# A change to a kernel

A Trainium2 kernel in Tile for eight cores. Each change is traced through the code before it is run; then its result is given, and at the end why.

## The inputs

From the reference program:

~~~python
kernel_name = 'mk_cond_seq_d1_seqx_r2_440f1b'
~~~

The reference program's inputs, by name, type and shape, before any split over the cores:

~~~text
x: bfloat16 [8, 512, 576]
cond_1152: bfloat16 [8, 576]
L0_cond_qkv_w: bfloat16 [576, 1728]
L0_cond_qkv_b: bfloat16 [1728]
L0_cond_out_w: bfloat16 [576, 576]
L0_cond_out_b: bfloat16 [576]
L0_cond_w1: bfloat16 [576, 2304]
L0_cond_b1: bfloat16 [2304]
L0_cond_w2: bfloat16 [2304, 576]
L0_cond_b2: bfloat16 [576]
L0_cond_ada_w: bfloat16 [576, 3456]
L0_cond_ada_b: bfloat16 [3456]
~~~

## The kernel

This version passes the check below.

~~~python
from concourse import bass, mybir
from concourse.masks import make_identity
from concourse.libnrt import PhysicalAddress
from concourse.replica_groups import get_dma_mask_from_physical, logical_to_physical_core_id
BF = mybir.dt.bfloat16
F32 = mybir.dt.float32
ACT = mybir.ActivationFunctionType
ALU = mybir.AluOpType
B, T, D, H, HD, E = 8, 512, 576, 16, 36, 4
F = E * D
EPS = 1e-6
KC = [(112 * i, 112) for i in range(4)] + [(448, 128)]
NT = T // 128
NM = F // 128
def input_shard_spec():
    ax = ("core_a", "core_b", "hbm")
    return {"x": (ax, None, None), "cond_1152": (ax, None)}
def kernel(tc, ins, outs):
    nc = tc.nc
    x, c = ins["x"], ins["cond_1152"]
    qkv_w, qkv_b = ins["L0_cond_qkv_w"], ins["L0_cond_qkv_b"]
    out_w, out_b = ins["L0_cond_out_w"], ins["L0_cond_out_b"]
    w1, b1 = ins["L0_cond_w1"], ins["L0_cond_b1"]
    w2, b2 = ins["L0_cond_w2"], ins["L0_cond_b2"]
    ada_w, ada_b = ins["L0_cond_ada_w"], ins["L0_cond_ada_b"]
    out = outs[0]
    def row_ap(src, offset, dims):
        a = src[:].copy()
        return bass.AP(tensor=a.tensor, offset=a.offset + offset, ap=[list(d) for d in dims])
    with (
        tc.sbuf_pool(name="w", bufs=1) as wp,
        tc.sbuf_pool(name="act", bufs=1) as ap_,
        tc.sbuf_pool(name="p", bufs=2) as pp,
        tc.sbuf_pool(name="tmp", bufs=2) as tp,
        tc.psum_pool(name="ps_s", bufs=2) as pss,
        tc.psum_pool(name="ps_p", bufs=4) as psp,
    ):
        vecs = wp.tile([64, 128], BF, name="vecs")
        nc.vector.memset(vecs[:], 0.0)
        xt = wp.tile([128, NT, D], BF, name="xt")
        ada01 = wp.tile([128, 5, 2 * D], BF, name="ada01")
        ada25 = wp.tile([128, 5, 4 * D], BF, name="ada25", tag="big")
        wqkv = wp.tile([128, 5, 3 * D], BF, name="wqkv", tag="wqkv")
        wo = wp.tile([128, 5, D], BF, name="wo")
        w1s = wp.tile([128, 5, F], BF, name="w1s")
        w2s = wp.tile([128, NM, D], BF, name="w2s")
        bc = wp.tile([128, 4, D], BF, name="bc")
        def load_kc(dst, src, c0, c1, eng, d0=None):
            e0 = c0 if d0 is None else d0
            e1 = e0 + c1 - c0
            eng.dma_start(out=dst[:112, 0:4, e0:e1], in_=src[0:448, c0:c1].rearrange("(k p) c -> p k c", p=112))
            eng.dma_start(out=dst[:, 4, e0:e1], in_=src[448:576, c0:c1])
        nc.sync.dma_start(out=xt[:], in_=x[0].rearrange("(p t) d -> p t d", t=NT))
        nc.scalar.dma_start(out=vecs[54:59, :], in_=row_ap(c, 0, [(112, 5), (1, 128)]))
        nc.scalar.dma_start(out=vecs[0:5, :], in_=row_ap(qkv_b, 0, [(108, 5), (1, 128)]))
        nc.scalar.dma_start(out=vecs[5:10, :], in_=row_ap(qkv_b, D, [(108, 5), (1, 128)]))
        nc.scalar.dma_start(out=vecs[10:11, :], in_=row_ap(qkv_b, 540, [(D, 1), (D, 2), (1, 64)]))
        nc.scalar.dma_start(out=vecs[11:16, :], in_=row_ap(qkv_b, 2 * D, [(112, 5), (1, 128)]))
        nc.scalar.dma_start(out=vecs[16:34, :], in_=row_ap(b1, 0, [(128, NM), (1, 128)]))
        for n, m in enumerate((0, 1, 3, 4)):
            nc.scalar.dma_start(out=vecs[34 + 5 * n : 39 + 5 * n, :], in_=row_ap(ada_b, m * D, [(112, 5), (1, 128)]))
        load_kc(ada01, ada_w, 0, 2 * D, nc.sync)
        for j in range(3):
            load_kc(wqkv, qkv_w, j * D, (j + 1) * D, nc.sync)
        load_kc(ada25, ada_w, 2 * D, 6 * D, nc.sync, 0)
        load_kc(wo, out_w, 0, D, nc.sync)
        for n, (src, o) in enumerate(((ada_b, 2 * D), (ada_b, 5 * D), (out_b, 0), (b2, 0))):
            nc.sync.dma_start(out=bc[:, n, :], in_=row_ap(src, o, [(0, 128), (1, D)]))
        load_kc(w1s, w1, 0, F, nc.sync)
        nc.sync.dma_start(out=w2s[:], in_=w2[:, :].rearrange("(k p) c -> p k c", p=128))
        identf = wp.tile([128, 128], F32, name="identf")
        make_identity(nc, identf[:])
        ident = wp.tile([128, 128], BF, name="ident")
        nc.vector.tensor_copy(ident[:], identf[:])
        mask = wp.tile([128, 3], F32, name="mask")
        for g in range(3):
            nc.vector.reduce_sum(mask[:, g : g + 1], identf[:, 36 * g : 36 * g + 36], axis=mybir.AxisListType.X)
        epsb = wp.tile([128, 1], F32, name="epsb")
        nc.vector.memset(epsb[:], EPS)
        nc.scalar.preload_act_table_set("natural_log_exp_and_others")
        vT_ps = psp.tile([128, 64], BF, name="vT_ps", tag="p")
        nc.tensor.transpose(vT_ps[:], vecs[:], ident[:64, :64])
        vT = wp.tile([128, 64], F32, name="vT")
        nc.vector.tensor_copy(vT[:], vT_ps[:])
        cT = vT[:, 54:59]
        sig = wp.tile([128, 5], F32, name="sig")
        nc.scalar.activation(sig[:], cT, ACT.Exp, scale=-1.0)
        nc.vector.tensor_scalar_add(sig[:], sig[:], 1.0)
        nc.vector.reciprocal(sig[:], sig[:])
        sc = wp.tile([128, 5], BF, name="sc")
        nc.vector.tensor_mul(sc[:], sig[:], cT)
        scb = wp.tile([128, 5, 128], BF, name="scb")
        nc.vector.tensor_copy(scb[:], sc[:].unsqueeze(2).broadcast_to([128, 5, 128]))
        def mods_col(name, pair, vrow):
            ps = psp.tile([128, 10], F32, name=name + "_ps", tag="p")
            first = True
            for kk, (k0, kn) in enumerate(KC):
                for n, m in enumerate(pair):
                    for ci, (c0, _) in enumerate(KC):
                        src = ada01 if m < 2 else ada25
                        col = (m if m < 2 else m - 2) * D + c0
                        nc.tensor.matmul(
                            ps[:, n * 5 + ci : n * 5 + ci + 1],
                            src[:kn, kk, col : col + 128],
                            sc[:kn, kk : kk + 1],
                            start=first,
                            stop=kk == 4,
                            skip_group_check=True,
                        )
                        first = False
            r = wp.tile([128, 10], F32, name=name)
            nc.vector.tensor_add(r[:], ps[:], vT[:, vrow : vrow + 10])
            nc.vector.tensor_scalar_add(r[:, 5:10], r[:, 5:10], 1.0)
            return r
        def mods_bc(name, m, brow):
            r = wp.tile([128, D], F32, name=name)
            for hf in range(2):
                ps = psp.tile([128, 288], F32, name=name + "_ps", tag="p")
                for kk, (k0, kn) in enumerate(KC):
                    col = (m - 2) * D + hf * 288
                    nc.tensor.matmul(ps[:], scb[:kn, kk, :], ada25[:kn, kk, col : col + 288], start=kk == 0, stop=kk == 4)
                nc.vector.tensor_add(r[:, hf * 288 : hf * 288 + 288], ps[:], bc[:, brow, hf * 288 : hf * 288 + 288])
            return r
        m01 = mods_col("m01", (0, 1), 34)
        def layer_norm(src, t, name):
            st = tp.tile([128, 2, 6], F32, name=name + "_st")
            for hf in range(2):
                nc.vector.bn_stats(st[:, hf, :], src[:, hf * 288 : hf * 288 + 288])
            mv = tp.tile([128, 2], F32, name=name + "_mv")
            nc.vector.bn_aggr(mv[:], st[:])
            lv = tp.tile([128, 1], F32, name=name + "_lv")
            nc.scalar.activation(lv[:], mv[:, 1:2], ACT.Ln, bias=epsb[:])
            rs = tp.tile([128, 1], F32, name=name + "_rs")
            nc.scalar.activation(rs[:], lv[:], ACT.Exp, scale=-0.5)
            xn = ap_.tile([128, D], BF, name=f"{name}_xn{t}", tag=f"xn{t}")
            nc.vector.tensor_scalar(xn[:], src, mv[:, 0:1], rs[:], ALU.subtract, ALU.mult)
            return xn
        def to_dT(xns, dst, evac):
            for kk, (k0, kn) in enumerate(KC):
                ps = psp.tile([128, T], BF, name="tps", tag="p")
                for t in range(NT):
                    nc.tensor.transpose(ps[:kn, t * 128 : t * 128 + 128], xns[t][:, k0 : k0 + kn], ident[:])
                evac(kk, kn, dst[:kn, kk, :], ps[:kn, :])
        xns = [layer_norm(xt[:, t, :], t, "ln1") for t in range(NT)]
        yT = ap_.tile([128, 5, T], BF, name="yT", tag="yT")
        def evac1(kk, kn, dst, ps):
            nc.vector.tensor_scalar(dst, ps, m01[:kn, 5 + kk : 6 + kk], m01[:kn, kk : kk + 1], ALU.mult, ALU.add)
        to_dT(xns, yT, evac1)
        qT = ap_.tile([128, 6, T], BF, name="qT", tag="qT")
        kTm = ap_.tile([128, H, T], BF, name="kTm", tag="kTm")
        nc.gpsimd.memset(kTm[:, 15, :], 0.0)
        V = ap_.tile([128, NT, H, HD + 1], BF, name="V", tag="V")
        nc.gpsimd.memset(V[:, :, :, HD : HD + 1], 1.0)
        w16 = wp.tile([128, 5, 128], BF, name="w16")
        nc.gpsimd.memset(w16[:], 0.0)
        for n in range(2):
            nc.gpsimd.tensor_copy(w16[:112, 0:4, 64 * n : 64 * n + 36], wqkv[:112, 0:4, n * D + 540 : n * D + 576])
            nc.gpsimd.tensor_copy(w16[:, 4, 64 * n : 64 * n + 36], wqkv[:, 4, n * D + 540 : n * D + 576])
        def proj(lhs_of):
            ps = psp.tile([128, T], F32, name="proj", tag="p")
            for kk, (k0, kn) in enumerate(KC):
                nc.tensor.matmul(ps[:], lhs_of(kk, kn), yT[:kn, kk, :], start=kk == 0, stop=kk == 4)
            return ps
        def qk_tile(i):
            if i < 5:
                ps = proj(lambda kk, kn: wqkv[:kn, kk, 108 * i : 108 * i + 128])
                nc.vector.tensor_scalar_add(qT[:, i, :], ps[:], vT[:, i : i + 1])
                ps = proj(lambda kk, kn: wqkv[:kn, kk, D + 108 * i : D + 108 * i + 128])
                kf = tp.tile([128, T], BF, name="kf")
                nc.vector.tensor_scalar_add(kf[:], ps[:], vT[:, 5 + i : 6 + i])
                for g in range(3):
                    nc.gpsimd.tensor_scalar_mul(kTm[:, 3 * i + g, :], kf[:], mask[:, g : g + 1])
            else:
                ps = proj(lambda kk, kn: w16[:kn, kk, :])
                nc.vector.tensor_scalar_add(qT[:, 5, :], ps[:], vT[:, 10:11])
                nc.vector.tensor_scalar_add(kTm[0:36, 15, :], ps[64:100, :], vT[64:100, 10:11])
        def v_tile(t):
            for hf in range(2):
                ps = psp.tile([128, 288], F32, name="vps", tag="p")
                for kk, (k0, kn) in enumerate(KC):
                    c0 = 2 * D + hf * 288
                    nc.tensor.matmul(ps[:], yT[:kn, kk, t * 128 : t * 128 + 128], wqkv[:kn, kk, c0 : c0 + 288], start=kk == 0, stop=kk == 4)
                nc.vector.tensor_copy(V[:, t, 8 * hf : 8 * hf + 8, 0:HD], ps[:].rearrange("p (h d) -> p h d", d=HD))
        attn = ap_.tile([128, NT, H, HD], BF, name="attn")
        def scores(u):
            P = pp.tile([128, NT, 2, T], BF, name="P")
            for kt in range(NT):
                s = pss.tile([128, 2, T], F32, name="s")
                for hh in range(2):
                    h = 2 * u + hh
                    nc.tensor.matmul(s[:, hh, :], kTm[:, h, kt * 128 : kt * 128 + 128], qT[:, h // 3, :], start=True, stop=True)
                nc.scalar.activation(P[:, kt], s[:], ACT.Exp, scale=1.0 / 6.0)
            return P
        def pv(u, P):
            o = psp.tile([128, NT, 2, HD + 1], F32, name="o", tag="p")
            for hh in range(2):
                for qt in range(NT):
                    for kt in range(NT):
                        nc.tensor.matmul(o[:, qt, hh, :], P[:, kt, hh, qt * 128 : qt * 128 + 128], V[:, kt, 2 * u + hh, :], start=kt == 0, stop=kt == 3)
            rz = tp.tile([128, NT, 2, 1], F32, name="rz")
            nc.vector.reciprocal(rz[:], o[:, :, :, HD : HD + 1])
            nc.vector.tensor_mul(attn[:, :, 2 * u : 2 * u + 2, :], o[:, :, :, 0:HD], rz[:].broadcast_to([128, NT, 2, HD]))
        qk_tile(0)
        Ps = {0: scores(0)}
        for t in range(NT):
            v_tile(t)
        need = {1: 1, 3: 2, 4: 3, 6: 4, 7: 5}
        m2 = m34 = m5 = None
        for u in range(1, 8):
            if u in need:
                qk_tile(need[u])
            Ps[u] = scores(u)
            pv(u - 1, Ps.pop(u - 1))
            if u == 4:
                m34 = mods_col("m34", (3, 4), 44)
            if u == 5:
                m2 = mods_bc("m2", 2, 0)
            if u == 6:
                m5 = mods_bc("m5", 5, 1)
        pv(7, Ps.pop(7))
        xb = ap_.tile([128, NT, D], F32, name="xb")
        bo2 = wp.tile([128, D], F32, name="bo2")
        nc.gpsimd.tensor_mul(bo2[:], m2[:], bc[:, 2, :])
        b2m = wp.tile([128, D], F32, name="b2m")
        nc.gpsimd.tensor_mul(b2m[:], m5[:], bc[:, 3, :])
        for t in range(NT):
            nc.gpsimd.tensor_add(xb[:, t, :], xt[:, t, :], bo2[:])
        aT = ap_.tile([128, 5, T], BF, name="aT", tag="qT")
        atn = attn[:].rearrange("p t h d -> p t (h d)")
        def evac2(kk, kn, dst, ps):
            nc.vector.tensor_scalar_add(dst, ps, vT[:kn, 11 + kk : 12 + kk])
        to_dT([atn[:, t, :] for t in range(NT)], aT, evac2)
        x2 = ap_.tile([128, NT, D], F32, name="x2")
        xn2 = []
        for t in range(NT):
            for hf in range(2):
                ps = psp.tile([128, 288], F32, name="ops", tag="p")
                sl = slice(hf * 288, hf * 288 + 288)
                for kk, (k0, kn) in enumerate(KC):
                    nc.tensor.matmul(ps[:], aT[:kn, kk, t * 128 : t * 128 + 128], wo[:kn, kk, sl], start=kk == 0, stop=kk == 4)
                nc.vector.tensor_mul(x2[:, t, sl], ps[:], m2[:, sl])
            nc.vector.tensor_add(x2[:, t, :], x2[:, t, :], xb[:, t, :])
            xn2.append(layer_norm(x2[:, t, :], t, "ln2"))
            nc.gpsimd.tensor_add(xb[:, t, :], x2[:, t, :], b2m[:])
        y2T = ap_.tile([128, 5, T], BF, name="y2T", tag="yT")
        def evac3(kk, kn, dst, ps):
            nc.vector.tensor_scalar(dst, ps, m34[:kn, 5 + kk : 6 + kk], m34[:kn, kk : kk + 1], ALU.mult, ALU.add)
        to_dT(xn2, y2T, evac3)
        hT = wp.tile([128, NM, T], BF, name="hT", tag="big")
        for mt in range(NM):
            ps = psp.tile([128, T], F32, name="hps", tag="p")
            for kk, (k0, kn) in enumerate(KC):
                nc.tensor.matmul(ps[:], w1s[:kn, kk, mt * 128 : mt * 128 + 128], y2T[:kn, kk, :], start=kk == 0, stop=kk == 4)
            nc.scalar.activation(hT[:, mt, :], ps[:], ACT.Gelu_apprx_tanh, bias=vT[:, 16 + mt : 17 + mt])
        fin = ap_.tile([128, NT, D], BF, name="fin", tag="V")
        rA = wp.tile([128, 2, 7, D], BF, name="rA", tag="wqkv")
        rB = ap_.tile([128, 2, 7, D], BF, name="rB", tag="kTm")
        nc.gpsimd.memset(rA[:], 0.0)
        nc.gpsimd.memset(rB[:], 0.0)
        recv = [rA[:, 0], rA[:, 1], rB[:, 0], rB[:, 1]]
        for t in range(NT):
            f = tp.tile([128, D], F32, name="f")
            for hf in range(2):
                sl = slice(hf * 288, hf * 288 + 288)
                ps = psp.tile([128, 288], F32, name="fps", tag="p")
                for mt in range(NM):
                    nc.tensor.matmul(ps[:], hT[:, mt, t * 128 : t * 128 + 128], w2s[:, mt, sl], start=mt == 0, stop=mt == NM - 1)
                nc.vector.tensor_mul(f[:, sl], ps[:], m5[:, sl])
            nc.vector.tensor_add(fin[:, t, :], f[:], xb[:, t, :])
        ov = out.rearrange("b (p t) d -> b p t d", t=NT)
        nc.sync.dma_start(out=ov[0], in_=fin[:])
        with tc.collective(replica_groups=[list(range(8))], shared_outs=[rA[:], rB[:]], sems=NT) as cc:
            for arm in tc.SwitchCoreId([mybir.EngineType.Pool], n=128):
                r = arm.logical % 8
                tgt = PhysicalAddress.from_phys(logical_to_physical_core_id(arm.logical - r), arm.pa.node_id)
                if r:
                    mask_ = get_dma_mask_from_physical(arm.pa.phys, tgt.phys)
                    for t in range(NT):
                        cc.remote_dma(recv[t][:, r - 1, :], fin[:, t, :], remote_sem=cc.sems[t], pid=tgt.pnc, routing_id=tgt.rid, dma_engine_mask=mask_)
                else:
                    cc.wait_entry_barrier(synchronizes=[])
                    for t in range(NT):
                        n = 0
                        for s in range(1, 8):
                            sp = logical_to_physical_core_id(arm.logical + s)
                            n += bin(get_dma_mask_from_physical(sp, arm.pa.phys)).count("1")
                        cc.wait_inc(cc.sems[t], n, acquire=[recv[t]])
        for t in range(NT):
            nc.sync.dma_start(out=ov[1:8, :, t, :].rearrange("b p d -> p b d"), in_=recv[t])
~~~

## The check

Each version is built for the chip and then run in the instruction-level simulator with its race detector on. The run must end, and the outputs must be finite and agree with the reference within bounds. A version can fail by a data race, a semaphore race, a deadlock, NaN or inf, wrong values, a read of memory that it has not written, or a refusal by the build. The simulator fills memory that was never written with NaN and refuses most reads of bytes that still belong to an earlier tile. Tile gives a tile its slot at its first write; tiles of one tag take their slots in the order in which the code first writes them, while other ready work may be reordered; a deadlock over slots is found when the kernel is built. The race detector takes semaphore waits and drains, with what follows from them, as order. Queue order serves between TensorE's matmuls and transposes, except in the row-tile case below; on another engine it does not order a compute instruction's write after an earlier compute instruction's read, whatever the distance. It also counts as data races, when nothing orders them, two engines on one PSUM bank and 32-partition quadrant, reads included; two matmuls from different row tiles of one tiling mode into one bank and quadrant; and two Pool instructions in which different Q7 cores both read or both write the same 16 partitions, the cores being counted from each operand's start partition. A wait on an engine's compute instruction covers its earlier compute instructions. Most reads of SBUF or PSUM bytes last written under another tensor's name are refused, padding included.

## Change 1, to the kernel above

~~~diff
--- before.py
+++ after.py
@@ -4,6 +4,8 @@
 from concourse.replica_groups import get_dma_mask_from_physical, logical_to_physical_core_id
 BF = mybir.dt.bfloat16
 F32 = mybir.dt.float32
+I32 = mybir.dt.int32
+AX = mybir.AxisListType.X
 ACT = mybir.ActivationFunctionType
 ALU = mybir.AluOpType
 B, T, D, H, HD, E = 8, 512, 576, 16, 36, 4
@@ -12,6 +14,7 @@
 KC = [(112 * i, 112) for i in range(4)] + [(448, 128)]
 NT = T // 128
 NM = F // 128
+LIMIT = 70.0 * 6.0
 def input_shard_spec():
     ax = ("core_a", "core_b", "hbm")
     return {"x": (ax, None, None), "cond_1152": (ax, None)}
@@ -30,12 +33,12 @@
     with (
         tc.sbuf_pool(name="w", bufs=1) as wp,
         tc.sbuf_pool(name="act", bufs=1) as ap_,
-        tc.sbuf_pool(name="p", bufs=2) as pp,
+        tc.sbuf_pool(name="p", bufs=3) as pp,
         tc.sbuf_pool(name="tmp", bufs=2) as tp,
         tc.psum_pool(name="ps_s", bufs=2) as pss,
         tc.psum_pool(name="ps_p", bufs=4) as psp,
     ):
-        vecs = wp.tile([64, 128], BF, name="vecs")
+        vecs = wp.tile([96, 128], BF, name="vecs")
         nc.vector.memset(vecs[:], 0.0)
         xt = wp.tile([128, NT, D], BF, name="xt")
         ada01 = wp.tile([128, 5, 2 * D], BF, name="ada01")
@@ -51,38 +54,40 @@
             eng.dma_start(out=dst[:112, 0:4, e0:e1], in_=src[0:448, c0:c1].rearrange("(k p) c -> p k c", p=112))
             eng.dma_start(out=dst[:, 4, e0:e1], in_=src[448:576, c0:c1])
         nc.sync.dma_start(out=xt[:], in_=x[0].rearrange("(p t) d -> p t d", t=NT))
-        nc.scalar.dma_start(out=vecs[54:59, :], in_=row_ap(c, 0, [(112, 5), (1, 128)]))
-        nc.scalar.dma_start(out=vecs[0:5, :], in_=row_ap(qkv_b, 0, [(108, 5), (1, 128)]))
-        nc.scalar.dma_start(out=vecs[5:10, :], in_=row_ap(qkv_b, D, [(108, 5), (1, 128)]))
-        nc.scalar.dma_start(out=vecs[10:11, :], in_=row_ap(qkv_b, 540, [(D, 1), (D, 2), (1, 64)]))
-        nc.scalar.dma_start(out=vecs[11:16, :], in_=row_ap(qkv_b, 2 * D, [(112, 5), (1, 128)]))
-        nc.scalar.dma_start(out=vecs[16:34, :], in_=row_ap(b1, 0, [(128, NM), (1, 128)]))
-        for n, m in enumerate((0, 1, 3, 4)):
-            nc.scalar.dma_start(out=vecs[34 + 5 * n : 39 + 5 * n, :], in_=row_ap(ada_b, m * D, [(112, 5), (1, 128)]))
+        nc.scalar.dma_start(out=vecs[64:69, :], in_=row_ap(c, 0, [(112, 5), (1, 128)]))
+        nc.scalar.dma_start(out=vecs[34:64, :], in_=row_ap(ada_b, 0, [(D, 6), (112, 5), (1, 128)]))
         load_kc(ada01, ada_w, 0, 2 * D, nc.sync)
+        nc.scalar.dma_start(out=vecs[0:10, 0:108], in_=row_ap(qkv_b, 0, [(D, 2), (108, 5), (1, 108)]))
+        for n in range(2):
+            nc.gpsimd.dma_start(out=vecs[10:11, 64 * n : 64 * n + 36], in_=row_ap(qkv_b, n * D + 540, [(36, 1), (1, 36)]))
+        nc.gpsimd.dma_start(out=vecs[11:16, :], in_=row_ap(qkv_b, 2 * D, [(112, 5), (1, 128)]))
+        nc.gpsimd.dma_start(out=vecs[16:34, :], in_=row_ap(b1, 0, [(128, NM), (1, 128)]))
         for j in range(3):
             load_kc(wqkv, qkv_w, j * D, (j + 1) * D, nc.sync)
         load_kc(ada25, ada_w, 2 * D, 6 * D, nc.sync, 0)
-        load_kc(wo, out_w, 0, D, nc.sync)
         for n, (src, o) in enumerate(((ada_b, 2 * D), (ada_b, 5 * D), (out_b, 0), (b2, 0))):
             nc.sync.dma_start(out=bc[:, n, :], in_=row_ap(src, o, [(0, 128), (1, D)]))
+        load_kc(wo, out_w, 0, D, nc.sync)
+        nc.sync.dma_start(out=w2s[:], in_=w2[:, :].rearrange("(k p) c -> p k c", p=128))
         load_kc(w1s, w1, 0, F, nc.sync)
-        nc.sync.dma_start(out=w2s[:], in_=w2[:, :].rearrange("(k p) c -> p k c", p=128))
         identf = wp.tile([128, 128], F32, name="identf")
         make_identity(nc, identf[:])
         ident = wp.tile([128, 128], BF, name="ident")
         nc.vector.tensor_copy(ident[:], identf[:])
-        mask = wp.tile([128, 3], F32, name="mask")
+        mask = wp.tile([128, 4], F32, name="mask")
         for g in range(3):
-            nc.vector.reduce_sum(mask[:, g : g + 1], identf[:, 36 * g : 36 * g + 36], axis=mybir.AxisListType.X)
-        epsb = wp.tile([128, 1], F32, name="epsb")
-        nc.vector.memset(epsb[:], EPS)
+            nc.vector.reduce_sum(mask[:, g : g + 1], identf[:, 36 * g : 36 * g + 36], axis=AX)
+        nc.vector.reduce_sum(mask[:, 3:4], identf[:, 0:108], axis=AX)
+        ones = wp.tile([128, 1], F32, name="ones")
+        nc.gpsimd.memset(ones[:], 1.0)
+        nhalf = wp.tile([128, 1], F32, name="nhalf")
+        nc.gpsimd.memset(nhalf[:], -0.5)
         nc.scalar.preload_act_table_set("natural_log_exp_and_others")
-        vT_ps = psp.tile([128, 64], BF, name="vT_ps", tag="p")
-        nc.tensor.transpose(vT_ps[:], vecs[:], ident[:64, :64])
-        vT = wp.tile([128, 64], F32, name="vT")
+        vT_ps = psp.tile([128, 96], BF, name="vT_ps", tag="p")
+        nc.tensor.transpose(vT_ps[:], vecs[:], ident[:96, :96])
+        vT = wp.tile([128, 96], F32, name="vT")
         nc.vector.tensor_copy(vT[:], vT_ps[:])
-        cT = vT[:, 54:59]
+        cT = vT[:, 64:69]
         sig = wp.tile([128, 5], F32, name="sig")
         nc.scalar.activation(sig[:], cT, ACT.Exp, scale=-1.0)
         nc.vector.tensor_scalar_add(sig[:], sig[:], 1.0)
@@ -91,7 +96,7 @@
         nc.vector.tensor_mul(sc[:], sig[:], cT)
         scb = wp.tile([128, 5, 128], BF, name="scb")
         nc.vector.tensor_copy(scb[:], sc[:].unsqueeze(2).broadcast_to([128, 5, 128]))
-        def mods_col(name, pair, vrow):
+        def mods_col(name, pair):
             ps = psp.tile([128, 10], F32, name=name + "_ps", tag="p")
             first = True
             for kk, (k0, kn) in enumerate(KC):
@@ -109,6 +114,7 @@
                         )
                         first = False
             r = wp.tile([128, 10], F32, name=name)
+            vrow = 34 + 5 * pair[0]
             nc.vector.tensor_add(r[:], ps[:], vT[:, vrow : vrow + 10])
             nc.vector.tensor_scalar_add(r[:, 5:10], r[:, 5:10], 1.0)
             return r
@@ -121,36 +127,43 @@
                     nc.tensor.matmul(ps[:], scb[:kn, kk, :], ada25[:kn, kk, col : col + 288], start=kk == 0, stop=kk == 4)
                 nc.vector.tensor_add(r[:, hf * 288 : hf * 288 + 288], ps[:], bc[:, brow, hf * 288 : hf * 288 + 288])
             return r
-        m01 = mods_col("m01", (0, 1), 34)
+        m01 = mods_col("m01", (0, 1))
         def layer_norm(src, t, name):
             st = tp.tile([128, 2, 6], F32, name=name + "_st")
             for hf in range(2):
                 nc.vector.bn_stats(st[:, hf, :], src[:, hf * 288 : hf * 288 + 288])
             mv = tp.tile([128, 2], F32, name=name + "_mv")
             nc.vector.bn_aggr(mv[:], st[:])
-            lv = tp.tile([128, 1], F32, name=name + "_lv")
-            nc.scalar.activation(lv[:], mv[:, 1:2], ACT.Ln, bias=epsb[:])
             rs = tp.tile([128, 1], F32, name=name + "_rs")
-            nc.scalar.activation(rs[:], lv[:], ACT.Exp, scale=-0.5)
+            nc.gpsimd.tensor_scalar_add(rs[:], mv[:, 1:2], EPS)
+            nc.gpsimd.tensor_tensor(rs[:], rs[:], nhalf[:], ALU.pow)
             xn = ap_.tile([128, D], BF, name=f"{name}_xn{t}", tag=f"xn{t}")
             nc.vector.tensor_scalar(xn[:], src, mv[:, 0:1], rs[:], ALU.subtract, ALU.mult)
             return xn
-        def to_dT(xns, dst, evac):
+        def affine(eng, dst, src, mul, add):
+            if eng == 0:
+                nc.vector.tensor_scalar(dst, src, mul, add, ALU.mult, ALU.add)
+            else:
+                nc.scalar.activation(dst, src, ACT.Identity, bias=add, scale=mul)
+        def to_dT(xns, dst, t0, evac):
+            w = 128 * len(xns)
             for kk, (k0, kn) in enumerate(KC):
-                ps = psp.tile([128, T], BF, name="tps", tag="p")
-                for t in range(NT):
-                    nc.tensor.transpose(ps[:kn, t * 128 : t * 128 + 128], xns[t][:, k0 : k0 + kn], ident[:])
-                evac(kk, kn, dst[:kn, kk, :], ps[:kn, :])
+                ps = psp.tile([128, w], BF, name="tps", tag="p")
+                for t, xn in enumerate(xns):
+                    nc.tensor.transpose(ps[:kn, t * 128 : t * 128 + 128], xn[:, k0 : k0 + kn], ident[:])
+                evac(kk, kn, dst[:kn, kk, t0 * 128 : t0 * 128 + w], ps[:kn, :])
         xns = [layer_norm(xt[:, t, :], t, "ln1") for t in range(NT)]
         yT = ap_.tile([128, 5, T], BF, name="yT", tag="yT")
-        def evac1(kk, kn, dst, ps):
-            nc.vector.tensor_scalar(dst, ps, m01[:kn, 5 + kk : 6 + kk], m01[:kn, kk : kk + 1], ALU.mult, ALU.add)
-        to_dT(xns, yT, evac1)
+        to_dT(xns, yT, 0, lambda kk, kn, dst, ps: affine(kk % 2, dst, ps, m01[:kn, 5 + kk : 6 + kk], m01[:kn, kk : kk + 1]))
         qT = ap_.tile([128, 6, T], BF, name="qT", tag="qT")
         kTm = ap_.tile([128, H, T], BF, name="kTm", tag="kTm")
         nc.gpsimd.memset(kTm[:, 15, :], 0.0)
+        nc.gpsimd.tensor_scalar_add(kTm[:, 15, :], kTm[:, 15, :], identf[:, 108:109])
         V = ap_.tile([128, NT, H, HD + 1], BF, name="V", tag="V")
         nc.gpsimd.memset(V[:, :, :, HD : HD + 1], 1.0)
+        qam = wp.tile([128, 6], F32, name="qam")
+        kam = wp.tile([128, 6], F32, name="kam")
+        nc.vector.memset(kam[:], 0.0)
         w16 = wp.tile([128, 5, 128], BF, name="w16")
         nc.gpsimd.memset(w16[:], 0.0)
         for n in range(2):
@@ -161,116 +174,157 @@
             for kk, (k0, kn) in enumerate(KC):
                 nc.tensor.matmul(ps[:], lhs_of(kk, kn), yT[:kn, kk, :], start=kk == 0, stop=kk == 4)
             return ps
+        def absmax(dst, src):
+            nc.vector.tensor_reduce(dst, src, AX, ALU.max, apply_absolute_value=True)
         def qk_tile(i):
             if i < 5:
                 ps = proj(lambda kk, kn: wqkv[:kn, kk, 108 * i : 108 * i + 128])
-                nc.vector.tensor_scalar_add(qT[:, i, :], ps[:], vT[:, i : i + 1])
+                nc.scalar.activation(qT[:, i, :], ps[:], ACT.Identity, bias=vT[:, i : i + 1], scale=mask[:, 3:4])
+                absmax(qam[:, i : i + 1], qT[:, i, :])
                 ps = proj(lambda kk, kn: wqkv[:kn, kk, D + 108 * i : D + 108 * i + 128])
                 kf = tp.tile([128, T], BF, name="kf")
-                nc.vector.tensor_scalar_add(kf[:], ps[:], vT[:, 5 + i : 6 + i])
+                nc.scalar.activation(kf[:], ps[:], ACT.Identity, bias=vT[:, 5 + i : 6 + i])
                 for g in range(3):
-                    nc.gpsimd.tensor_scalar_mul(kTm[:, 3 * i + g, :], kf[:], mask[:, g : g + 1])
+                    nc.vector.tensor_scalar(kTm[:, 3 * i + g, :], kf[:], mask[:, g : g + 1], identf[:, 108 + g : 109 + g], ALU.mult, ALU.add)
+                absmax(kam[:, i : i + 1], kf[:])
             else:
                 ps = proj(lambda kk, kn: w16[:kn, kk, :])
-                nc.vector.tensor_scalar_add(qT[:, 5, :], ps[:], vT[:, 10:11])
+                nc.scalar.activation(qT[:, 5, :], ps[:], ACT.Identity, bias=vT[:, 10:11])
+                absmax(qam[:, 5:6], qT[:, 5, :])
                 nc.vector.tensor_scalar_add(kTm[0:36, 15, :], ps[64:100, :], vT[64:100, 10:11])
+                absmax(kam[0:36, 5:6], kTm[0:36, 15, :])
         def v_tile(t):
             for hf in range(2):
                 ps = psp.tile([128, 288], F32, name="vps", tag="p")
                 for kk, (k0, kn) in enumerate(KC):
                     c0 = 2 * D + hf * 288
                     nc.tensor.matmul(ps[:], yT[:kn, kk, t * 128 : t * 128 + 128], wqkv[:kn, kk, c0 : c0 + 288], start=kk == 0, stop=kk == 4)
-                nc.vector.tensor_copy(V[:, t, 8 * hf : 8 * hf + 8, 0:HD], ps[:].rearrange("p (h d) -> p h d", d=HD))
+                nc.scalar.copy(V[:, t, 8 * hf : 8 * hf + 8, 0:HD], ps[:].rearrange("p (h d) -> p h d", d=HD))
+        for i in (0, 1, 2, 3, 5, 4):
+            qk_tile(i)
+        qk = wp.tile([128, 6], F32, name="qk")
+        nc.vector.tensor_mul(qk[:], qam[:], kam[:])
+        qkm = wp.tile([128, 3, 6], F32, name="qkm")
+        for g in range(3):
+            nc.vector.tensor_scalar_mul(qkm[:, g, :], qk[:], mask[:, g : g + 1])
+        bound_ps = psp.tile([1, 18], F32, name="bound_ps", tag="p")
+        nc.tensor.matmul(bound_ps[:], ones[:], qkm[:].rearrange("p g i -> p (g i)"), start=True, stop=True)
+        bound = wp.tile([1, 1], F32, name="bound")
+        nc.vector.reduce_max(bound[:], bound_ps[:], axis=AX)
+        safe = wp.tile([1, 1], I32, name="safe")
+        nc.vector.tensor_scalar(safe[:], bound[:], LIMIT, None, ALU.is_le)
+        for t in range(NT):
+            v_tile(t)
+        m2 = mods_bc("m2", 2, 0)
+        safe_r = nc.values_load(
+            safe[:], engines=[mybir.EngineType.PE, mybir.EngineType.DVE], min_val=0, max_val=1,
+            skip_runtime_bounds_check_because="a comparison gives 0 or 1",
+        )
+        with tc.If(safe_r < 1):
+            mx = tp.tile([128, 128], BF, name="mx")
+            nc.vector.memset(mx[:], 0.0)
+            for i in range(6):
+                for qt in range(NT):
+                    sl = slice(qt * 128, qt * 128 + 128)
+                    for g in range(3 if i < 5 else 1):
+                        ps = psp.tile([128, T], F32, name="srow", tag="p")
+                        nc.tensor.matmul(ps[:], qT[:, i, sl], kTm[:, 3 * i + g, :], start=True, stop=True)
+                        nc.vector.tensor_reduce(mx[:, 108 + g : 109 + g], ps[:], AX, ALU.max, negate=True)
+                    mps = psp.tile([128, 128], BF, name="mps", tag="p")
+                    nc.tensor.transpose(mps[:], mx[:], ident[:])
+                    nc.vector.tensor_add(qT[:, i, sl], qT[:, i, sl], mps[:])
+        xb = ap_.tile([128, NT, D], F32, name="xb")
+        bo2 = wp.tile([128, D], F32, name="bo2")
+        for kk, (k0, kn) in enumerate(KC):
+            nc.gpsimd.tensor_mul(wo[:kn, kk, :], wo[:kn, kk, :], m2[:kn, :])
+        nc.gpsimd.tensor_mul(bo2[:], m2[:], bc[:, 2, :])
+        for t in range(NT):
+            nc.gpsimd.tensor_add(xb[:, t, :], xt[:, t, :], bo2[:])
         attn = ap_.tile([128, NT, H, HD], BF, name="attn")
-        def scores(u):
-            P = pp.tile([128, NT, 2, T], BF, name="P")
-            for kt in range(NT):
-                s = pss.tile([128, 2, T], F32, name="s")
+        atn = attn[:].rearrange("p t h d -> p t (h d)")
+        x2 = ap_.tile([128, NT, D], F32, name="x2")
+        aT = ap_.tile([128, 5, T], BF, name="aT")
+        y2T = ap_.tile([128, 5, T], BF, name="y2T", tag="yT")
+        def scores(u, half):
+            P = pp.tile([128, 2, 2, 2, 256], BF, name="P")
+            for kp in range(2):
+                s = pss.tile([128, 2, 2, 256], F32, name="s")
                 for hh in range(2):
                     h = 2 * u + hh
-                    nc.tensor.matmul(s[:, hh, :], kTm[:, h, kt * 128 : kt * 128 + 128], qT[:, h // 3, :], start=True, stop=True)
-                nc.scalar.activation(P[:, kt], s[:], ACT.Exp, scale=1.0 / 6.0)
+                    for k2 in range(2):
+                        kt = 2 * kp + k2
+                        nc.tensor.matmul(s[:, hh, k2, :], kTm[:, h, kt * 128 : kt * 128 + 128], qT[:, h // 3, half * 256 : half * 256 + 256], start=True, stop=True)
+                nc.scalar.activation(P[:, kp], s[:], ACT.Exp, scale=1.0 / 6.0)
             return P
-        def pv(u, P):
-            o = psp.tile([128, NT, 2, HD + 1], F32, name="o", tag="p")
+        def pv(u, half, P):
+            o = psp.tile([128, 2, 2, HD + 1], F32, name="o", tag="p")
             for hh in range(2):
-                for qt in range(NT):
+                for qt in range(2):
                     for kt in range(NT):
-                        nc.tensor.matmul(o[:, qt, hh, :], P[:, kt, hh, qt * 128 : qt * 128 + 128], V[:, kt, 2 * u + hh, :], start=kt == 0, stop=kt == 3)
-            rz = tp.tile([128, NT, 2, 1], F32, name="rz")
+                        nc.tensor.matmul(o[:, qt, hh, :], P[:, kt // 2, hh, kt % 2, qt * 128 : qt * 128 + 128], V[:, kt, 2 * u + hh, :], start=kt == 0, stop=kt == 3)
+            rz = tp.tile([128, 2, 2, 1], F32, name="rz")
             nc.vector.reciprocal(rz[:], o[:, :, :, HD : HD + 1])
-            nc.vector.tensor_mul(attn[:, :, 2 * u : 2 * u + 2, :], o[:, :, :, 0:HD], rz[:].broadcast_to([128, NT, 2, HD]))
-        qk_tile(0)
-        Ps = {0: scores(0)}
+            nc.vector.tensor_mul(attn[:, 2 * half : 2 * half + 2, 2 * u : 2 * u + 2, :], o[:, :, :, 0:HD], rz[:].broadcast_to([128, 2, 2, HD]))
+        def out_proj(half):
+            ts = [2 * half, 2 * half + 1]
+            to_dT([atn[:, t, :] for t in ts], aT, ts[0], lambda kk, kn, dst, ps: nc.vector.tensor_scalar_add(dst, ps, vT[:kn, 11 + kk : 12 + kk]))
+            xn2 = []
+            for t in ts:
+                for hf in range(2):
+                    ps = psp.tile([128, 288], F32, name="ops", tag="p")
+                    sl = slice(hf * 288, hf * 288 + 288)
+                    for kk, (k0, kn) in enumerate(KC):
+                        nc.tensor.matmul(ps[:], aT[:kn, kk, t * 128 : t * 128 + 128], wo[:kn, kk, sl], start=kk == 0, stop=kk == 4)
+                    nc.vector.tensor_add(x2[:, t, sl], ps[:], xb[:, t, sl])
+                xn2.append(layer_norm(x2[:, t, :], t, "ln2"))
+            to_dT(xn2, y2T, ts[0], lambda kk, kn, dst, ps: affine(0, dst, ps, m34[:kn, 5 + kk : 6 + kk], m34[:kn, kk : kk + 1]))
+        pend = None
+        for half in range(2):
+            for u in range(8):
+                P = scores(u, half)
+                if pend is not None:
+                    pv(*pend)
+                pend = (u, half, P)
+                if half == 0 and u == 2:
+                    m5 = mods_bc("m5", 5, 1)
+                    b2m = wp.tile([128, D], F32, name="b2m")
+                    nc.gpsimd.tensor_mul(b2m[:], m5[:], bc[:, 3, :])
+                    for mt in range(NM):
+                        nc.gpsimd.tensor_mul(w2s[:, mt, :], w2s[:, mt, :], m5[:])
+                if half == 0 and u == 5:
+                    m34 = mods_col("m34", (3, 4))
+                if half == 1 and u == 1:
+                    out_proj(0)
+        pv(*pend)
+        out_proj(1)
         for t in range(NT):
-            v_tile(t)
-        need = {1: 1, 3: 2, 4: 3, 6: 4, 7: 5}
-        m2 = m34 = m5 = None
-        for u in range(1, 8):
-            if u in need:
-                qk_tile(need[u])
-            Ps[u] = scores(u)
-            pv(u - 1, Ps.pop(u - 1))
-            if u == 4:
-                m34 = mods_col("m34", (3, 4), 44)
-            if u == 5:
-                m2 = mods_bc("m2", 2, 0)
-            if u == 6:
-                m5 = mods_bc("m5", 5, 1)
-        pv(7, Ps.pop(7))
-        xb = ap_.tile([128, NT, D], F32, name="xb")
-        bo2 = wp.tile([128, D], F32, name="bo2")
-        nc.gpsimd.tensor_mul(bo2[:], m2[:], bc[:, 2, :])
-        b2m = wp.tile([128, D], F32, name="b2m")
-        nc.gpsimd.tensor_mul(b2m[:], m5[:], bc[:, 3, :])
-        for t in range(NT):
-            nc.gpsimd.tensor_add(xb[:, t, :], xt[:, t, :], bo2[:])
-        aT = ap_.tile([128, 5, T], BF, name="aT", tag="qT")
-        atn = attn[:].rearrange("p t h d -> p t (h d)")
-        def evac2(kk, kn, dst, ps):
-            nc.vector.tensor_scalar_add(dst, ps, vT[:kn, 11 + kk : 12 + kk])
-        to_dT([atn[:, t, :] for t in range(NT)], aT, evac2)
-        x2 = ap_.tile([128, NT, D], F32, name="x2")
-        xn2 = []
-        for t in range(NT):
-            for hf in range(2):
-                ps = psp.tile([128, 288], F32, name="ops", tag="p")
-                sl = slice(hf * 288, hf * 288 + 288)
-                for kk, (k0, kn) in enumerate(KC):
-                    nc.tensor.matmul(ps[:], aT[:kn, kk, t * 128 : t * 128 + 128], wo[:kn, kk, sl], start=kk == 0, stop=kk == 4)
-                nc.vector.tensor_mul(x2[:, t, sl], ps[:], m2[:, sl])
-            nc.vector.tensor_add(x2[:, t, :], x2[:, t, :], xb[:, t, :])
-            xn2.append(layer_norm(x2[:, t, :], t, "ln2"))
             nc.gpsimd.tensor_add(xb[:, t, :], x2[:, t, :], b2m[:])
-        y2T = ap_.tile([128, 5, T], BF, name="y2T", tag="yT")
-        def evac3(kk, kn, dst, ps):
-            nc.vector.tensor_scalar(dst, ps, m34[:kn, 5 + kk : 6 + kk], m34[:kn, kk : kk + 1], ALU.mult, ALU.add)
-        to_dT(xn2, y2T, evac3)
         hT = wp.tile([128, NM, T], BF, name="hT", tag="big")
-        for mt in range(NM):
-            ps = psp.tile([128, T], F32, name="hps", tag="p")
-            for kk, (k0, kn) in enumerate(KC):
-                nc.tensor.matmul(ps[:], w1s[:kn, kk, mt * 128 : mt * 128 + 128], y2T[:kn, kk, :], start=kk == 0, stop=kk == 4)
-            nc.scalar.activation(hT[:, mt, :], ps[:], ACT.Gelu_apprx_tanh, bias=vT[:, 16 + mt : 17 + mt])
         fin = ap_.tile([128, NT, D], BF, name="fin", tag="V")
         rA = wp.tile([128, 2, 7, D], BF, name="rA", tag="wqkv")
         rB = ap_.tile([128, 2, 7, D], BF, name="rB", tag="kTm")
-        nc.gpsimd.memset(rA[:], 0.0)
-        nc.gpsimd.memset(rB[:], 0.0)
         recv = [rA[:, 0], rA[:, 1], rB[:, 0], rB[:, 1]]
-        for t in range(NT):
-            f = tp.tile([128, D], F32, name="f")
-            for hf in range(2):
-                sl = slice(hf * 288, hf * 288 + 288)
-                ps = psp.tile([128, 288], F32, name="fps", tag="p")
-                for mt in range(NM):
-                    nc.tensor.matmul(ps[:], hT[:, mt, t * 128 : t * 128 + 128], w2s[:, mt, sl], start=mt == 0, stop=mt == NM - 1)
-                nc.vector.tensor_mul(f[:, sl], ps[:], m5[:, sl])
-            nc.vector.tensor_add(fin[:, t, :], f[:], xb[:, t, :])
+        def ffn(half):
+            cs = slice(half * 256, half * 256 + 256)
+            for m2_ in range(NM // 2):
+                ps = psp.tile([128, 2, 256], F32, name="hps", tag="p")
+                for j in range(2):
+                    mt = 2 * m2_ + j
+                    for kk, (k0, kn) in enumerate(KC):
+                        nc.tensor.matmul(ps[:, j, :], w1s[:kn, kk, mt * 128 : mt * 128 + 128], y2T[:kn, kk, cs], start=kk == 0, stop=kk == 4)
+                    nc.scalar.activation(hT[:, mt, cs], ps[:, j, :], ACT.Gelu_apprx_tanh, bias=vT[:, 16 + mt : 17 + mt])
+            for t in (2 * half, 2 * half + 1):
+                for hf in range(2):
+                    sl = slice(hf * 288, hf * 288 + 288)
+                    ps = psp.tile([128, 288], F32, name="fps", tag="p")
+                    for mt in range(NM):
+                        nc.tensor.matmul(ps[:], hT[:, mt, t * 128 : t * 128 + 128], w2s[:, mt, sl], start=mt == 0, stop=mt == NM - 1)
+                    nc.vector.tensor_add(fin[:, t, sl], ps[:], xb[:, t, sl])
+        ffn(0)
+        ffn(1)
         ov = out.rearrange("b (p t) d -> b p t d", t=NT)
-        nc.sync.dma_start(out=ov[0], in_=fin[:])
         with tc.collective(replica_groups=[list(range(8))], shared_outs=[rA[:], rB[:]], sems=NT) as cc:
-            for arm in tc.SwitchCoreId([mybir.EngineType.Pool], n=128):
+            for arm in tc.SwitchCoreId([mybir.EngineType.Pool, mybir.EngineType.SP], n=128):
                 r = arm.logical % 8
                 tgt = PhysicalAddress.from_phys(logical_to_physical_core_id(arm.logical - r), arm.pa.node_id)
                 if r:
@@ -285,5 +339,5 @@
                             sp = logical_to_physical_core_id(arm.logical + s)
                             n += bin(get_dma_mask_from_physical(sp, arm.pa.phys)).count("1")
                         cc.wait_inc(cc.sems[t], n, acquire=[recv[t]])
-        for t in range(NT):
-            nc.sync.dma_start(out=ov[1:8, :, t, :].rearrange("b p d -> p b d"), in_=recv[t])
+                        nc.sync.dma_start(out=ov[0, :, t, :], in_=fin[:, t, :])
+                        nc.sync.dma_start(out=ov[1:8, :, t, :].rearrange("b p d -> p b d"), in_=recv[t])
~~~

### Trace

1. Hunks in order.
- Constants I32, AX, LIMIT=420.
- P pool: three slots. vecs: 96 rows.
- vecs loads regrouped: c to rows 64:69, all of ada_b to 34:64, q/k biases to columns 0:108 only.
- wo, w2s and w1s loads reordered.
- mask: four columns. epsb replaced by ones and nhalf.
- vT: 96 columns. mods_col computes vrow.
- layer_norm: rstd on Pool with pow.
- affine alternates DVE and ACT. to_dT takes t0.
- kTm gains "one" rows 108+g. qam/kam hold absolute maxima.
- bound, safe and a tc.If on PE and DVE.
- wo and w2s scaled in place by m2 and m5.
- Attention split into two query halves. aT has its own tag.
- rA/rB memsets removed. FFN by half.
- Output DMAs moved into the r == 0 arm, with SP in the switch.

2. vecs coverage. The memset writes 96 rows. ada_b: last index 5*576+4*112+127 = 3455, inside 3456. Source (6,5,128) and destination (30,128) both hold 3840 elements. q/k: 2*5*108 = 1080 on both sides, last k index 576+432+107 = 1115. Row 10 gets 0:36 and 64:100, the rest is zero. c ends at 448+127 = 575. The SBUF side keeps its partitions in dim 0 as written; whether the builder splits it is not shown, though the passing row 10 load already had unequal ranks.

3. mods_col rows. (0,1) gives 34:44, which are m0 and m1. (3,4) gives 34+15 = 49:59, which are m3 and m4. cT at 64:69 matches. The transpose of [96,128] with `ident[:96, :96]` gives [128,96] bf16, an even count. Correct.

4. Does the extra row disturb scores? qT rows 108:128 are ps*0 + vT, and vT there is 0 because only 108 columns were loaded. kTm[:,3i+g] = kf*mask_g + identf[:,108+g], so row 108+g is 1 and the other high rows are 0. The products are 0 unless the If adds a shift. Head 15: Pool memset, then add of identf column 108, then DVE writes rows 0:36. w16 has zero columns 36:64 and 100:128, so qT[108,5] = 0; q-tile rows 64:100 meet zeros in kTm. Tile orders Pool before DVE on that tile.

5. Bound. qam*kam per partition, masked by group, summed over partitions by a [128,1] x [128,18] fp32 matmul. kf's rows above 108 hold other columns, but qam is 0 there. kam[:,5] is memset and then rows 0:36 written, so no unwritten read. |s| <= 420 gives exp(70) = 2.5e30, times 512 about 1.3e33: finite in fp32 and in bf16. The lower end, exp(-70), is still normal.

6. The If branch uses only PE and DVE, the two engines given to values_load. For i=0, qt=0: three scores, each negated maximum into mx column 108+g, transposed to rows 108+g, added to qT. One PSUM input per DVE instruction. At i=5 columns 109 and 110 are stale from i=4, but kTm[:,15] is 0 in those rows. Rounding of the shift is common to a query's numerator and denominator, so it cancels. mx is bf16 out of a max, not an accumulation. psp slots: srow and mps each have one DVE reader, and a later tile waits for a slot that such a reader frees.

7. layer_norm: rs = var+EPS, then rs to the power of nhalf, in place, elementwise on 128 partitions. Each Q7 core reads its own partitions, starting at 0 in both instructions, so the Trainium skill's warning in "GPSIMD Engine Reference" about other cores' partitions does not bite. All operands are SBUF. Whether Pool takes pow is not stated by the Trainium skill.

8. affine on ACT: bf16 PSUM in, SBUF out, bias and scale [kn,1] fp32. Legal. DVE and ACT take different ps tiles, so different banks.

9. PSUM budget: s is 2*2*256*4 = 4096 bytes = two banks, twice: 4. psp 4. Total 8. In s, each hh is one bank holding k2=0 and 1, each a single start+stop matmul on disjoint 256-column ranges; the second start clears bits, not data. In hps, ACT reads j=0 while PE would write j=1 of the same bank: a collision? Both are one tile, and Tile's bank tracking serializes two engines on one bank, so the read is ordered.

10. Attention indexing. P[:, kp] takes s as (hh,k2,q); pv reads `P[:, kt // 2, hh, kt % 2, ...]`: kt=3 reads kp=1, k2=1, correct. o is (qt,hh,37), attn[:, 2*half:2*half+2, 2u:2u+2] matches, rz broadcasts over HD. Trips: (0,0) no pv; (0,1) runs pv(0,0); (1,0) runs pv(7,0); (1,1) runs pv(0,1), then out_proj(0), whose attn tiles 0 and 1 are complete. m34 was made at (0,5). The last pv(7,1) precedes out_proj(1). Two P tiles are live against three slots.

11. Scaling. m2 is the same row on every partition, so wo*m2 scales output columns; x2 = ps + xt + m2*out_b. w2s*m5 likewise, and xb = x2 + m5*b2 is written after out_proj(1), before ffn reads it. m2 precedes the wo scaling; m5 precedes the w2s scaling. The algebra equals the old version up to bf16 rounding of the weights.

12. Single-slot tags. y2T follows yT, whose last reader is v_tile. hT follows ada25, last read by m34. fin follows V, whose last pv comes first. ln2 xn follows ln1 xn, already transposed. No cycle.

13. Space. Weights about 119.2 KB, xt 4.6, act about 65.2 (with aT 5120, x2 and xb 9216 each), P 3*4096 = 12288, temporaries about 3.5: near 205,000 bytes against about 212,800. The margin exceeds 5 KiB.

14. Memsets removed. Are unwritten bytes of rA/rB read? Only the r == 0 arm reads recv[t], after wait_inc with acquire=[recv[t]]. Slices 0..6 are written by r=1..7 at [:, r-1, :], 128 partitions by 576: complete. Other cores no longer read recv. Could a remote write land while wqkv or kTm is in use? The tiles are given as shared_outs, so the collective is their first user, and senders start after the entry barrier. How the builder places that ready signal without a prior write is not printed.

15. Output. SP is in the switch list, so an SP DMA in the arm is possible. It depends on recv[t] through the acquire. Cores with r != 0 now write no output; formerly they wrote their own sample and zeros to batches 1:8, which cannot match a full result, so only the receiving core's output can be compared.

16. Weighing: no fault follows from the printed lines. The riskiest new access is the read of recv[t] without memset, closed by `cc.wait_inc(cc.sems[t], n, acquire=[recv[t]])` and the seven full slices. Residual doubts are builder acceptance of pow on Pool, first use through shared_outs, and the unwritten outputs on seven cores. The forecast is a pass.

Verdict before the run: it passes the check (chance of passing: 70 in 100).

### Result

The version passed the check.

## Why change 1 passed

A near version read memory that it had not written, or went out of bounds:

~~~text
concourse.bass_interp.WorkerFailure: Worker process crashed during simulation: 8 (exit code 1)
Worker 8 raised RuntimeError: Attempt to read data for sbuf tensor rA_1597 (id: 118) accessed memory that's potentially conflicting with
- wqkv_117 (line 46, id: 10)
~~~

From that version to this one:

~~~diff
--- before.py
+++ after.py
@@ -325,5 +325,5 @@
         ov = out.rearrange("b (p t) d -> b p t d", t=NT)
         with tc.collective(replica_groups=[list(range(8))], shared_outs=[rA[:], rB[:]], sems=NT) as cc:
-            for arm in tc.SwitchCoreId([mybir.EngineType.Pool], n=128):
+            for arm in tc.SwitchCoreId([mybir.EngineType.Pool, mybir.EngineType.SP], n=128):
                 r = arm.logical % 8
                 tgt = PhysicalAddress.from_phys(logical_to_physical_core_id(arm.logical - r), arm.pa.node_id)
@@ -340,5 +340,4 @@
                             n += bin(get_dma_mask_from_physical(sp, arm.pa.phys)).count("1")
                         cc.wait_inc(cc.sems[t], n, acquire=[recv[t]])
-        for t in range(NT):
-            nc.sync.dma_start(out=ov[0, :, t, :], in_=fin[:, t, :])
-            nc.sync.dma_start(out=ov[1:8, :, t, :].rearrange("b p d -> p b d"), in_=recv[t])
+                        nc.sync.dma_start(out=ov[0, :, t, :], in_=fin[:, t, :])
+                        nc.sync.dma_start(out=ov[1:8, :, t, :].rearrange("b p d -> p b d"), in_=recv[t])
~~~

The place most likely to break is the read of `recv[t]`. Change 1 removed `nc.gpsimd.memset(rA[:], 0.0)` and its rB twin. The slices `recv[t][:, r - 1, :]` are filled only on the core whose `r` is 0, by the seven other cores' `cc.remote_dma`. On those seven cores nothing writes rA, and its tag "wqkv" leaves the old weights in the slot.

The near version read `recv[t]` after the join, on every core. Its message names exactly this: a read of rA_1597 that conflicts with wqkv_117. Worker 8 is likely a core with nonzero `r`; the message does not say. In this version both output DMAs stand in the `r == 0` arm, under `for arm in tc.SwitchCoreId([mybir.EngineType.Pool, mybir.EngineType.SP], n=128)`, which brings the SP queue into the switch. There `cc.wait_inc(cc.sems[t], n, acquire=[recv[t]])` makes the later read wait for the count, and slices 0 to 6 are all filled. In the original kernel the memsets protected the reads on all cores.

The deciding rule, that most reads of bytes last written under another tensor's name are refused, comes from the stated check and the message.

The trace in hindsight. The forecast was right. Step 14 decided it: after the memsets go, only the `r == 0` arm reads `recv[t]`, and seven full slices arrive. Step 15 rightly supports it with SP in the switch. 

Step 14's "senders start after the entry barrier" is a guess: `cc.wait_entry_barrier` is printed only in the receiving arm, and the ready signal is not. Step 15's view of which outputs are compared is also an inference. The pass settles, for the build and simulator, that Pool takes `ALU.pow`, that rA and rB may be first used through `shared_outs`, and that seven cores may leave `ov` unwritten. It settles none of these for the chip.

To carry over. When a receive buffer's clearing memset is removed and its slot is reused by tag, check on every core that something writes the bytes before each read; reads of bytes that only the receiving core gets can sit inside the receiving arm, on an engine the switch covers.
